# A change to a kernel

A Trainium2 kernel in raw Bass. Each change is traced through the code before it is run; then its result is given, and at the end why.

## The inputs

From the reference program:

~~~python
kernel_name = 'mk_seq_preln_d2_jaxref_r8_ab8d63'
~~~

The reference program's inputs, by name, type and shape:

~~~text
L0_attn_x: float32 [1, 1024, 256]
L0_attn_Wq: float32 [256, 256]
L0_attn_Wk: float32 [256, 256]
L0_attn_Wv: float32 [256, 256]
L0_attn_Wo: float32 [256, 256]
L0_ffn_w_gate_up: float32 [2048, 256]
L0_ffn_w_down: float32 [256, 1024]
L1_attn_wq: float32 [256, 2048]
L1_attn_wk: float32 [256, 512]
L1_attn_wv: float32 [256, 512]
L1_attn_wo: float32 [2048, 256]
L1_ffn_w_fc: float32 [1024, 256]
L1_ffn_w_proj: float32 [256, 1024]
~~~

## The kernel

This version passes the check below. Parts that the changes do not touch are left out, as marked.

~~~python
from contextlib import ExitStack
import concourse.bass as bass
from concourse import mybir
F32 = mybir.dt.float32
F32R = mybir.dt.float32r
F16 = mybir.dt.float16
BF16 = mybir.dt.bfloat16
ALU = mybir.AluOpType
ACT = mybir.ActivationFunctionType
AX = mybir.AxisListType
P = 128
BANK = 512
LN_EPS = 1e-5
BIT_EPS = 1e-6
Q_B = 128.0
MASKED = -1e30
def transformer_program(nc, x_in, wq_a, wk_a, wv_a, wo_a, w_gate_up, w_down,
                        wq_b, wk_b, wv_b, wo_b, w_fc, w_proj, cos_in, sin_in, out):
    T, C = x_in.shape[1], x_in.shape[2]
    NT = T // P
    KC = C // P
    F = w_down.shape[1]
    NF = F // P
    HEAD = 64
    NG = wk_b.shape[1] // HEAD
    NH = wq_b.shape[1] // HEAD
    assert NH == 4 * NG and T == 1024 and C == 256 and F == 1024
    base = (nc.sbuf_base + 31) // 32 * 32
    def sb(name, kb, shape, dt):
        return nc.alloc_sbuf_tensor_at(name, [P] + shape, dt, offset=base + int(kb * 1024))
    x = sb("x", 0, [NT, C], F32)
    xnT_hi = sb("xnT_hi", 8, [KC, T], F32R)
# ... lines 33 to 64 left out
    above = sb("above", 202, [2 * F], F16)
    tern = sb("tern", 56, [2, 2 * F], F16)
    fcT = sb("fcT", 96.5, [NF, KC, P], F16)
    pjT = sb("pjT", 100.5, [KC, NF, P], F16)
    rope_nat = sb("rope_nat", 34, [T], F32)
    cs = sb("cs", 38, [NT, P], F32)
    wv_nat = sb("wv_nat", 42, [KC, NG * HEAD], F32)
    wv_diag = sb("wv_diag", 54, [P], F32)
    wv_hi = sb("wv_hi", 46, [KC, NG * HEAD], F32R)
    wv_lo = sb("wv_lo", 50, [KC, NG * HEAD], F32R)
    v_hi = sb("v_hi", 80, [NT, NG, HEAD + 1], F16)
    v_lo = sb("v_lo", 88.25, [NT, NG * HEAD], F16)
    KQ = 5 * HEAD
    wkq_hi = sb("wkq_hi", 64.5, [KC, KQ], F32R)
    wkq_lo = sb("wkq_lo", 67, [KC, KQ], F32R)
    wo_nat = sb("wo_nat", 69.5, [2, C], F32)
    wo_hi = sb("wo_hi", 71.5, [2, C], F32R)
    wo_lo = sb("wo_lo", 73.5, [2, C], F32R)
    wkq_nat = sb("wkq_nat", 75.5, [KC, KQ], F32)
    t_cos = [sb(f"t_cos{b}", 35 + 1.25 * b, [5, HEAD], F32) for b in range(2)]
    t_sin = [sb(f"t_sin{b}", 124 + 1.25 * b, [5, HEAD], F32) for b in range(2)]
    roped = sb("roped", 112, [NT, 3 * P], F32)
    k_hi = [sb(f"k_hi{b}", 138 + 8 * b, [T], F32R) for b in range(2)]
    k_lo = [sb(f"k_lo{b}", 142 + 8 * b, [T], F32R) for b in range(2)]
    q_hi = [sb(f"q_hi{p}", 154 + 8 * p, [T], F32R) for p in range(2)]
    q_lo = [sb(f"q_lo{p}", 158 + 8 * p, [T], F32R) for p in range(2)]
    probs = [sb(f"probs{b}", 42 + 9 * b, [18 * P], F32) for b in range(2)]
    p16_hi = [sb(f"p16_hi{b}", 186 + 9 * b, [18 * P], F16) for b in range(2)]
    p16_lo = [sb(f"p16_lo{b}", 190.5 + 9 * b, [18 * P], F16) for b in range(2)]
    pT_hi = [sb(f"pT_hi{b}", kb, [18, P], F16) for b, kb in enumerate((26, 30.5, 104.5))]
    pT_lo = [sb(f"pT_lo{b}", kb, [18, P], F16) for b, kb in enumerate((60, 128, 132.5))]
    o32 = [sb(f"o32{b}", kb, [4, HEAD], F32) for b, kb in enumerate((109.5, 110.5, 78, 79))]
    oT_hi = sb("oT_hi", 170, [2, T], F32R)
    oT_lo = sb("oT_lo", 178, [2, T], F32R)
    scratch = [sb(f"scratch{b}", 139 + 0.5 * b, [P], F32) for b in range(5)]
    y = sb("y", 26, [NT, C], F32)
# ... lines 101 to 107 left out
    bit = sb("bit", 164, [11, NT], F32)
    def col(i, n=1):
        return small[:, i:i + n]
    neg_half = col(0)
    abs_sum = col(1, 2)
    gam = col(3, 2)
    thr = col(5, 2)
    nthr = col(7, 2)
    ngam = col(9, 2)
    wv_max = col(11)
    v_inv = col(13)
    v_scale = col(14)
    wv_all = col(15)
    nmax = small[:, 28:36]
    s_nmax = col(20, 2)
    s_scaled = col(22, 2)
    s_sum = col(24, 2)
    s_rec = col(26, 2)
    lrec = small[:, 44:52].rearrange("p (s u) -> p s u", s=2)
    def mean_of(st, i):
        return moments[:, st, 2 * i:2 * i + 1]
    with ExitStack() as ctx:
        PS = ctx.enter_context(nc.psum_tensor("PS", [P, 8 * BANK], F32))
        def bank(b, n=1):
            return PS[:, b * BANK:(b + n) * BANK]
        def two_chunks(b):
            return bank(b, 2).rearrange("p (m n) -> p m n", m=2)[:, :, 0:C]
        def sem(name):
            return ctx.enter_context(nc.semaphore(name))
# ... lines 137 to 169 left out
        above_done, tern_done = sem("above_done"), sem("tern_done")
        ternT_landed = sem("ternT_landed")
        wv_max_done, wv_all_done, v_scale_done = sem("wv_max_done"), sem("wv_all_done"), sem("v_scale_done")
        wv_diag_done, wv_spread_done = sem("wv_diag_done"), sem("wv_spread_done")
        wv_hi_done, wv_lo_done = sem("wv_hi_done"), sem("wv_lo_done")
        v_done, v_hi_done, v_lo_done = sem("v_done"), sem("v_hi_done"), sem("v_lo_done")
        csT_done, cs_kept = sem("csT_done"), sem("cs_kept")
        wkq_hi_done, wkq_split = sem("wkq_hi_done"), sem("wkq_split")
        wo_hi_done, wo_split = sem("wo_hi_done"), sem("wo_split")
        roped_raw, rope_mul, rope_added = sem("roped_raw"), sem("rope_mul"), sem("rope_added")
        qkT_done, qk_hi_done, qk_lo_done = sem("qkT_done"), sem("qk_hi_done"), sem("qk_lo_done")
        scores_done, nmax_done, exp_done = sem("scores_done"), sem("nmax_done"), sem("exp_done")
        p_hi_done, p_lo_done = sem("p_hi_done"), sem("p_lo_done")
# ... lines 183 to 196 left out
        def rows(w):
            return w.rearrange("(c p) n -> p c n", p=P)
        STEPS = 8 * NG
        PV_LAG = 3
        def of_step(G):
            g, n = G // 8, G % 8
            return g, n, n // 4, n % 4
        def blocks(G, part):
            r = G % 4
            return 4 - r if part else 5 + r
        def q_tile(G, part):
            return blocks(G, part) - 1
        def part_cols(G, part):
            n = 2 * blocks(G, 0)
            return slice(n, 18) if part else slice(0, n)
        JOBS = {0: ("q1t0", "q1t1", "r0"), 1: ("r1", "r2", "ot2"), 2: ("r3", "r4", ""), 3: ("ot3", "r5", "r6"),
                4: ("kt0", "wo0", "r7"), 5: ("", "wo1", "kt1"), 6: ("q0t0", "wo2", "q0t1"), 7: ("ot0", "wo3", "ot1")}
        def owner(G, name):
            g = G // 8
            if name[:2] == "wo" or name in ("ot2", "ot3"):
                return g - 1
            return g if name[:2] in ("ot", "q1") else g + 1
        def job(G, slot):
            if not 0 <= G < STEPS:
                return ""
            name = JOBS[G % 8][slot]
            return name if name and 0 <= owner(G, name) < NG else ""
        RING = []
        for G in range(STEPS):
            RING += [(G, job(G, 0))] if job(G, 0) else []
            RING += [(G, "pv")] if G >= PV_LAG else []
            RING += [(G, job(G, slot)) for slot in (1, 2) if job(G, slot)]
        RING += [(STEPS, "pv"), (STEPS + 1, "pv"), (STEPS + 1, "ot2"), (STEPS + 2, "pv"), (STEPS + 2, "ot3")]
        def side_bank(G, name):
            return 6 + RING.index((G, name)) % 2
        def qk_index(G, name):
            gg = owner(G, name)
            return {"q1t": 4 + 6 * gg, "kt": 6 * gg, "q0t": 2 + 6 * gg}[name[:-1]] + int(name[-1])
        HALVES = [slice(0, BANK), slice(BANK, 2 * BANK)]
        V_BANK = [0, 1, 6, 7, 0, 1, 2, 3]
        SCORE_BANK = ((0, 2), (4, 5))
        Q_SCALE = HEAD ** -0.5
        def both_heads(part):
            first, second = SCORE_BANK[part]
            return bank(first, 2 * (second - first)).rearrange("p (a n) -> p a n", a=2)
        def o_cols(oT, m):
            o = oT[:, m // 2, :]
            if m % 2:
                return o.rearrange("p (a n) -> p a n", a=4)[:, 0::3, :]
            return o[:, 2 * P:6 * P].rearrange("p (a n) -> p a n", a=2)
        block = ctx.enter_context(nc.Block())
        @block.sync
        def _(sp):
# ... lines 250 to 264 left out
            def load_wkq(g):
                sp.dma_start(wkq_nat[:, :, 0:HEAD], rows(wk_b)[:, :, g * HEAD:(g + 1) * HEAD]).then_inc(wkq_landed, 16)
                sp.dma_start(wkq_nat[:, :, HEAD:KQ],
                             rows(wq_b)[:, :, 4 * g * HEAD:4 * (g + 1) * HEAD]).then_inc(wkq_landed, 16)
            def load_wo(g):
                sp.dma_start(wo_nat[:], wo_b[2 * g * P:2 * (g + 1) * P, :].rearrange("(c p) n -> p c n", p=P))\
                  .then_inc(wo_landed, 16)
# ... lines 272 to 274 left out
            sp.dma_start(fcT[:].rearrange("p b q n -> p (b q) n"), tern[:, 0, :], transpose=True)\
              .then_inc(ternT_landed, 16)
            sp.dma_start(pjT[:].rearrange("p c i n -> p (c i) n"), tern[:, 1, :], transpose=True)\
              .then_inc(ternT_landed, 16)
            sp.wait_ge(wkq_split, 1)
            load_wkq(1)
            sp.wait_ge(ternT_landed, 32)
            def transpose_hi(G):
                sp.wait_ge(p_hi_done, 2 * G + 2)
                sp.dma_start(pT_hi[G % 3][:], p16_hi[G % 2][:], transpose=True).then_inc(pT_hi_landed[G % 3], 16)
            def transpose_lo(G):
                sp.wait_ge(p_lo_done, 2 * G + 2)
                sp.dma_start(pT_lo[G % 3][:], p16_lo[G % 2][:], transpose=True).then_inc(pT_lo_landed[G % 3], 16)
# ... lines 288 to 317 left out
            def rstd_pair(st, j, eps):
                v = moments[:, st, 4 * j + 1:4 * j + 4:2]
                pool.wait_ge(moments_done, st * NT + 2 * j + 2)
                nc.gpsimd.tensor_scalar(v, v, eps, None, ALU.add).then_inc(var_eps_done, 1)
                pool.wait_ge(var_eps_done, 4 * st + j + 1)
                nc.gpsimd.tensor_tensor(v, v, neg_half.broadcast_to([P, 2]), ALU.pow).then_inc(rstd_done, 1)
# ... lines 324 to 347 left out
            def rstd(st, i, eps):
                v = moments[:, st, 2 * i + 1:2 * i + 2]
                pool.wait_ge(moments_done, st * NT + i + 1)
                nc.gpsimd.tensor_scalar(v, v, eps, None, ALU.add).then_inc(var_eps_done, 1)
                pool.wait_ge(var_eps_done, (st - 1) * NT + i + 1)
                nc.gpsimd.tensor_tensor(v, v, neg_half, ALU.pow).then_inc(rstd_done, 1)
            def h_low(n):
                pool.wait_ge(h_hi_done, n + 1)
                nc.gpsimd.tensor_tensor(hT_lo[:, n, :], h32[:, n % 3, :], hT_hi[:, n, :].bitcast(F32),
                                        ALU.subtract).then_inc(h_lo_done, 1)
# ... lines 358 to 361 left out
            def split_wkq_low(g):
                pool.wait_ge(wkq_hi_done, g + 1)
                nc.gpsimd.tensor_tensor(wkq_lo[:], wkq_nat[:], wkq_hi[:].bitcast(F32),
                                        ALU.subtract).then_inc(wkq_split, 1)
            def split_wo_low(g):
                pool.wait_ge(wo_hi_done, g + 1)
                nc.gpsimd.tensor_tensor(wo_lo[:], wo_nat[:], wo_hi[:].bitcast(F32), ALU.subtract).then_inc(wo_split, 1)
            def rope_add(r):
                t, b = r % NT, r % 2
                pool.wait_ge(rope_mul, r + 1)
                both = [P, 2, HEAD]
                nc.gpsimd.tensor_tensor(roped[:, t, 0:P].rearrange("p (h d) -> p h d", h=2),
                                        t_cos[b][:, 0:1, :].broadcast_to(both),
                                        t_sin[b][:, 0:1, :].broadcast_to(both), ALU.add)
                nc.gpsimd.tensor_tensor(roped[:, t, P:3 * P], t_cos[b][:, 1:5, :].rearrange("p h d -> p (h d)"),
                                        t_sin[b][:, 1:5, :].rearrange("p h d -> p (h d)"),
                                        ALU.add).then_inc(rope_added, 1)
            def p_low(G, part):
                sl = part_cols(G, part)
                cols = slice(sl.start * P, sl.stop * P)
                pool.wait_ge(p_hi_done, 2 * G + part + 1)
                if G >= 2 and part == 0:
                    pool.wait_ge(pT_lo_landed[(G - 2) % 3], 16 * ((G - 2) // 3 + 1))
                nc.gpsimd.tensor_tensor(p16_lo[G % 2][:, cols], probs[G % 2][:, cols], p16_hi[G % 2][:, cols],
                                        ALU.subtract).then_inc(p_lo_done, 1)
# ... lines 387 to 410 left out
            def z_mean(t):
                pool.wait_ge(gelu_done, t + 1)
                nc.gpsimd.tensor_scalar(bit[:, 9, t:t + 1], bit[:, 8, t:t + 1], -1.0 / F, None,
                                        ALU.mult).then_inc(z_mean_done, 1)
            def z_rstd(t):
                v = bit[:, 10, t:t + 1]
                pool.wait_ge(z_squares_done, t + 1)
                nc.gpsimd.tensor_scalar(v, v, 1.0 / F, BIT_EPS, ALU.mult, ALU.add).then_inc(z_var_done, 1)
                pool.wait_ge(z_var_done, t + 1)
                nc.gpsimd.tensor_tensor(v, v, neg_half, ALU.pow).then_inc(z_rstd_done, 1)
# ... lines 421 to 426 left out
        def _(act):
            def x_high(st, hf, c, b):
                act.wait_ge(xT_done, 4 * st + 2 * hf + c + 1)
                dst = (yT_hi if st == 3 else xnT_hi)[:, c, hf * BANK:(hf + 1) * BANK]
                nc.scalar.copy(dst, bank(b)).then_inc(xT_hi_done, 1)
            def w_high(k):
                act.wait_ge(wT_done, k + 1)
                dst = wguT_hi[:, k % 2, (k // 2) * BANK:(k // 2 + 1) * BANK] if k < 8 else wdnT_hi[:, 2 * (k - 8):2 * (k - 7), :]
                src = bank(4 + k % 4) if k < 8 else bank(4 + k % 4).rearrange("p (i n) -> p i n", i=2)
                nc.scalar.copy(dst, src).then_inc(wT_hi_done, 1)
# ... lines 437 to 445 left out
            for m in range(KC):
                act.wait_ge(soft_dve, 2)
                nc.scalar.activation(attn_a[:, m, :], bank(m)[:, 0:C], ACT.Exp,
                                     bias=s_scaled[:, m:m + 1], scale=8 ** -0.5,
                                     accum_out=s_sum[:, m:m + 1]).then_inc(soft_act, 1)
            x_high(0, 1, 1, 7)
            for k in range(3):
# ... lines 453 to 459 left out
            for k in range(5, 8):
                w_high(k)
            nc.scalar.activation(col(61), s_sum[:, 0:1], ACT.Silu)
            for c in range(KC):
                x_high(1, 0, c, 4 + c)
# ... lines 465 to 488 left out
            def split_wkq_high(g):
                act.wait_ge(wkq_landed, 32 * (g + 1))
                if g:
                    act.wait_ge(roped_raw, NT * g)
                nc.scalar.copy(wkq_hi[:], wkq_nat[:]).then_inc(wkq_hi_done, 1)
            def split_wo_high(g):
                act.wait_ge(wo_landed, 16 * (g + 1))
                if g:
                    act.wait_ge(x_added, 8 + 4 * g)
                nc.scalar.copy(wo_hi[:], wo_nat[:]).then_inc(wo_hi_done, 1)
            def v_high(t):
                act.wait_ge(v_done, t + 1)
                act.wait_ge(v_scale_done, 3)
                nc.scalar.activation(v_hi[:, t, :, 0:HEAD], bank(V_BANK[t]).rearrange("p (g d) -> p g d", g=NG),
                                     ACT.Copy, scale=v_scale).then_inc(v_hi_done, 1)
            def qk_high(which, par, half, b, index):
                act.wait_ge(qkT_done, index + 1)
                if which == "k":
                    nc.scalar.copy(k_hi[par][:, HALVES[half]], bank(b)).then_inc(qk_hi_done, 1)
                else:
                    nc.scalar.mul(q_hi[par][:, HALVES[half]], bank(b), Q_SCALE).then_inc(qk_hi_done, 1)
            def oT_high(gg, m, b):
                act.wait_ge(oT_done, 4 * gg + m + 1)
                nc.scalar.copy(o_cols(oT_hi, m), bank(b).rearrange("p (a n) -> p a n", a=2)).then_inc(oT_hi_done, 1)
            def side(G, slot):
                name = job(G, slot)
                if name[:2] in ("q1", "q0"):
                    qk_high("q", int(name[1]), int(name[-1]), side_bank(G, name), qk_index(G, name))
                elif name[:2] == "kt":
                    qk_high("k", owner(G, name) % 2, int(name[-1]), side_bank(G, name), qk_index(G, name))
                elif name[:2] == "ot":
                    oT_high(owner(G, name), int(name[-1]), side_bank(G, name))
            def exp_unit(G, u):
                part, a = u // 2, u % 2
                w = blocks(G, part) * P
                start = part_cols(G, part).start * P + a * w
                act.wait_ge(nmax_done, 2 * G + part + 1)
                if G >= 2 and u == 0:
                    act.wait_ge(p_lo_done, 2 * (G - 2) + 2)
                src = SCORE_BANK[part][a] * BANK
                nc.scalar.activation(probs[G % 2][:, start:start + w], PS[:, src:src + w], ACT.Exp,
                                     bias=nmax[:, 4 * (G % 2) + u:4 * (G % 2) + u + 1]).then_inc(exp_done, 1)
            def p_high(G, part):
                sl = part_cols(G, part)
                cols = slice(sl.start * P, sl.stop * P)
                act.wait_ge(exp_done, 4 * G + 2 * part + 2)
                if G >= 2 and part == 0:
                    act.wait_ge(pT_hi_landed[(G - 2) % 3], 16 * ((G - 2) // 3 + 1))
                nc.scalar.copy(p16_hi[G % 2][:, cols], probs[G % 2][:, cols]).then_inc(p_hi_done, 1)
            split_wkq_high(0)
            for c in range(KC):
                x_high(2, 0, c, c)
            v_high(0)
            v_high(1)
            for c in range(KC):
                x_high(2, 1, c, 2 + c)
            for t in range(2, NT):
                v_high(t)
            qk_high("k", 0, 0, 4, 0)
            qk_high("q", 0, 0, 6, 1)
            qk_high("k", 0, 1, 5, 2)
            qk_high("q", 0, 1, 7, 3)
            split_wkq_high(1)
            for G in range(STEPS):
                g, n, p, r = of_step(G)
                side(G, 0)
                if G:
                    p_high(G - 1, 1)
                exp_unit(G, 0)
                exp_unit(G, 1)
                side(G, 1)
                exp_unit(G, 2)
                exp_unit(G, 3)
# ... lines 562 to 571 left out
            def z_high(t):
                act.wait_ge(zT_done, t + 1)
                nc.scalar.copy(zT_hi[:, t % 2], bank(4, 2).rearrange("p (i n) -> p i n", i=NF)).then_inc(zT_hi_done, 1)
            def gelu_of(t):
                act.wait_ge(fc_done, t + 1)
                if t >= 2:
                    act.wait_ge(z_squares_done, t - 1)
                nc.scalar.activation(gelu[:, t % 2, :], bank(2 * (t % 2), 2), ACT.Gelu, scale=bit[:, 3, t:t + 1],
                                     accum_out=bit[:, 8, t:t + 1]).then_inc(gelu_done, 1)
            def centre(t):
                act.wait_ge(z_mean_done, t + 1)
                if t >= 2:
                    act.wait_ge(zT_done, t - 1)
                nc.scalar.activation(z[:, t % 2, :], gelu[:, t % 2, :], ACT.Identity,
                                     bias=bit[:, 9, t:t + 1]).then_inc(z_centred, 1)
            def squares(t):
                if t:
                    act.wait_ge(z_squares_done, t)
                nc.scalar.activation(square[:], gelu[:, t % 2, :], ACT.Square, bias=bit[:, 9, t:t + 1],
                                     accum_out=bit[:, 10, t:t + 1]).then_inc(z_squares_done, 1)
# ... lines 592 to 607 left out
        def _(dve):
            def tile_moments(st, i):
                nc.vector.bn_stats(stats[:, 6 * i:6 * i + 6], x[:, i, :]).then_inc(stats_done, 1)
                dve.wait_ge(stats_done, st * NT + i + 1)
                nc.vector.bn_aggr(moments[:, st, 2 * i:2 * i + 2], stats[:, 6 * i:6 * i + 6]).then_inc(moments_done, 1)
            def normalise(st, i):
                dve.wait_ge(rstd_done, 4 * st + i // 2 + 1 if st < 2 else NT + i + 1)
                nc.vector.tensor_scalar(xn[:, i, :], x[:, i, :], mean_of(st, i), moments[:, st, 2 * i + 1:2 * i + 2],
                                        ALU.subtract, ALU.mult).then_inc(xn_done, 1)
            def x_low(st, hf, c, b):
                dve.wait_ge(xT_hi_done, 4 * st + 2 * hf + c + 1)
                sl = slice(hf * BANK, (hf + 1) * BANK)
                nc.vector.tensor_tensor(xnT_lo[:, c, sl], bank(b), xnT_hi[:, c, sl].bitcast(F32),
                                        ALU.subtract).then_inc(xT_lo_done, 1)
# ... lines 622 to 630 left out
            def w_low(k):
                dve.wait_ge(wT_hi_done, k + 1)
                if k < 8:
                    sl = slice((k // 2) * BANK, (k // 2 + 1) * BANK)
                    nc.vector.tensor_tensor(wguT_lo[:, k % 2, sl], bank(4 + k % 4), wguT_hi[:, k % 2, sl].bitcast(F32),
                                            ALU.subtract).then_inc(wT_lo_done, 1)
                else:
                    sl = slice(2 * (k - 8), 2 * (k - 7))
                    nc.vector.tensor_tensor(wdnT_lo[:, sl, :], bank(4 + k % 4).rearrange("p (i n) -> p i n", i=2),
                                            wdnT_hi[:, sl, :].bitcast(F32), ALU.subtract).then_inc(wT_lo_done, 1)
# ... lines 641 to 652 left out
            dve.wait_ge(soft_act, 2)
            nc.vector.reciprocal(s_rec, s_sum).then_inc(soft_dve, 1)
            dve.wait_ge(soft_dve, 3)
            for m in range(KC):
# ... lines 657 to 670 left out
            def add_pair(j, b, count):
                nc.vector.tensor_tensor(x[:, 2 * j:2 * j + 2, :], bank(b).rearrange("p (t n) -> p t n", t=2),
                                        x[:, 2 * j:2 * j + 2, :], ALU.add).then_inc(x_added, 1)
                dve.wait_ge(x_added, count)
            def mixed_add(j):
                dve.wait_ge(mixed_done, j + 1)
                add_pair(j, j, j + 1)
            def mixed_moments(j):
                tile_moments(1, 2 * j)
                tile_moments(1, 2 * j + 1)
            def mixed_pair(j):
                mixed_add(j)
                mixed_moments(j)
# ... lines 684 to 696 left out
            def h_tile(n):
                dve.wait_ge(silu_done, n + 1)
                if n >= 3:
                    dve.wait_ge(h_lo_done, n - 2)
                nc.vector.tensor_tensor(h32[:, n % 3, :], silu[:, n % 2, :], bank(2 * (n % 2) + 1),
                                        ALU.mult).then_inc(h_done, 1)
                dve.wait_ge(h_done, n + 1)
                nc.vector.tensor_copy(hT_hi[:, n, :], h32[:, n % 3, :]).then_inc(h_hi_done, 1)
            def add_down(j):
                dve.wait_ge(down_done, j + 1)
                add_pair(j, 4 + j, 4 + j + 1)
            def ternary(m):
                nat = ((wfc_nat, wpj_nat)[m])[:].rearrange("p a b -> p (a b)")
                if m:
                    dve.wait_ge(tern_done, 1)
                nc.vector.tensor_scalar(above[:], nat, thr[:, m:m + 1], None, ALU.is_gt).then_inc(above_done, 1)
                dve.wait_ge(above_done, m + 1)
                nc.vector.scalar_tensor_tensor(out=tern[:, m, :], in0=nat, scalar=nthr[:, m:m + 1], in1=above[:],
                                               op0=ALU.is_lt, op1=ALU.subtract).then_inc(tern_done, 1)
            for n in range(2 * NF):
# ... lines 717 to 747 left out
                if n == 10:
                    dve.wait_ge(wv_hi_done, 1)
                    nc.vector.tensor_tensor(wv_lo[:], wv_nat[:], wv_hi[:].bitcast(F32),
                                            ALU.subtract).then_inc(wv_lo_done, 1)
                if n == 11:
# ... lines 753 to 761 left out
                if n == 15:
                    normalise(2, 1)
                    normalise(2, 2)
                    normalise(2, 3)
            def v_low(t):
                dve.wait_ge(v_hi_done, t + 1)
                nc.vector.scalar_tensor_tensor(out=v_lo[:, t, :].rearrange("p (g d) -> p g d", g=NG),
                                               in0=bank(V_BANK[t]).rearrange("p (g d) -> p g d", g=NG),
                                               scalar=v_scale, in1=v_hi[:, t, :, 0:HEAD], op0=ALU.mult,
                                               op1=ALU.subtract).then_inc(v_lo_done, 1)
            def rope_products(r, b):
                t, d = r % NT, r % 2
                dve.wait_ge(roped_raw, r + 1)
                if r >= 2:
                    dve.wait_ge(rope_added, r - 1)
                heads = [P, 5, HEAD]
                raw = bank(b)[:, 0:KQ].rearrange("p (h d) -> p h d", h=5)
                nc.vector.tensor_tensor(t_cos[d][:], raw, cs[:, t, 0:HEAD].unsqueeze(1).broadcast_to(heads), ALU.mult)
                halves = [P, 5, 2, HEAD // 2]
                turned = bank(b)[:, 0:KQ].rearrange("p (h two d) -> p h two d", h=5, two=2)[:, :, ::-1, :]
                sines = cs[:, t, HEAD:P].rearrange("p (two d) -> p two d", two=2).unsqueeze(1).broadcast_to(halves)
                nc.vector.tensor_tensor(t_sin[d][:].rearrange("p h (two d) -> p h two d", two=2), turned, sines,
                                        ALU.mult).then_inc(rope_mul, 1)
            def qk_low(which, par, half, b, index):
                dve.wait_ge(qk_hi_done, index + 1)
                if which == "k":
                    nc.vector.tensor_tensor(k_lo[par][:, HALVES[half]], bank(b), k_hi[par][:, HALVES[half]].bitcast(F32),
                                            ALU.subtract).then_inc(qk_lo_done, 1)
                else:
                    nc.vector.scalar_tensor_tensor(out=q_lo[par][:, HALVES[half]], in0=bank(b), scalar=Q_SCALE,
                                                   in1=q_hi[par][:, HALVES[half]].bitcast(F32), op0=ALU.mult,
                                                   op1=ALU.subtract).then_inc(qk_lo_done, 1)
            add_down(2)
            tile_moments(2, 4)
# ... lines 796 to 802 left out
            normalise(2, 5)
            normalise(2, 6)
            normalise(2, 7)
            dve.wait_ge(cs_kept, 1)
            rope_products(0, 4)
            rope_products(1, 5)
            v_low(0)
            v_low(1)
            rope_products(2, 4)
            rope_products(3, 5)
            for c in range(KC):
                x_low(2, 1, c, 2 + c)
            v_low(2)
            v_low(3)
            rope_products(4, 4)
            rope_products(5, 5)
            v_low(4)
            v_low(5)
            rope_products(6, 4)
            rope_products(7, 5)
            v_low(6)
            v_low(7)
            qk_low("k", 0, 0, 4, 0)
            qk_low("q", 0, 0, 6, 1)
            qk_low("k", 0, 1, 5, 2)
            qk_low("q", 0, 1, 7, 3)
            def row_max(G, part):
                first = 4 * (G % 2) + 2 * part
                dve.wait_ge(scores_done, 2 * G + part + 1)
                nc.vector.tensor_reduce(nmax[:, first:first + 2], both_heads(part)[:, :, 0:blocks(G, part) * P],
                                        AX.X, ALU.max, negate=True).then_inc(nmax_done, 1)
            def normalise_o(G, b):
                o = bank(b)[:, 0:4 * (HEAD + 1)].rearrange("p (u d) -> p u d", u=4)
                dve.wait_ge(pv_done, G + 1)
                nc.vector.reciprocal(lrec[:, G % 2, :], o[:, :, HEAD]).then_inc(recip_done, 1)
                dve.wait_ge(recip_done, G + 1)
                nc.vector.tensor_tensor(o32[G % 4][:], o[:, :, 0:HEAD],
                                        lrec[:, G % 2, :].unsqueeze(2).broadcast_to([P, 4, HEAD]),
                                        ALU.mult).then_inc(norm_done, 1)
            def oT_low(gg, m, b):
                dve.wait_ge(oT_hi_done, 4 * gg + m + 1)
                nc.vector.tensor_tensor(o_cols(oT_lo, m), bank(b).rearrange("p (a n) -> p a n", a=2),
                                        o_cols(oT_hi, m).bitcast(F32), ALU.subtract).then_inc(oT_lo_done, 1)
            def add_out(count, j, b):
                dve.wait_ge(wo_done, count)
                nc.vector.scalar_tensor_tensor(out=x[:, 2 * j:2 * j + 2, :],
                                               in0=bank(b).rearrange("p (t n) -> p t n", t=2), scalar=v_inv,
                                               in1=x[:, 2 * j:2 * j + 2, :], op0=ALU.mult,
                                               op1=ALU.add).then_inc(x_added, 1)
            def side(G, slot):
                name = job(G, slot)
                if name[:2] in ("q1", "q0"):
                    qk_low("q", int(name[1]), int(name[-1]), side_bank(G, name), qk_index(G, name))
                elif name[:2] == "kt":
                    qk_low("k", owner(G, name) % 2, int(name[-1]), side_bank(G, name), qk_index(G, name))
                elif name[:2] == "ot":
                    oT_low(owner(G, name), int(name[-1]), side_bank(G, name))
                elif name[:2] == "wo":
                    j = int(name[-1])
                    add_out(4 * owner(G, name) + j + 1, j, side_bank(G, name))
                elif name[:1] == "r":
                    rope_products(NT * owner(G, name) + int(name[-1]), side_bank(G, name))
            for G in range(STEPS):
                side(G - 1, 2)
                row_max(G, 0)
                side(G, 0)
                if G >= PV_LAG:
                    normalise_o(G - PV_LAG, side_bank(G, "pv"))
                row_max(G, 1)
                side(G, 1)
            side(STEPS - 1, 2)
            for G in range(STEPS, STEPS + PV_LAG):
                normalise_o(G - PV_LAG, side_bank(G, "pv"))
                if G == STEPS + 1:
                    oT_low(NG - 1, 2, side_bank(G, "ot2"))
                if G == STEPS + 2:
                    oT_low(NG - 1, 3, side_bank(G, "ot3"))
            ADDS = 8 + 4 * (NG - 1)
            steps = [0]
            def step(ins):
                steps[0] += 1
                ins.then_inc(bit_step, 1)
                dve.wait_ge(bit_step, steps[0])
# ... lines 886 to 905 left out
            def y_low(hf):
                for c in range(KC):
                    dve.wait_ge(xT_hi_done, 12 + 2 * hf + c + 1)
                    sl = slice(hf * BANK, (hf + 1) * BANK)
                    nc.vector.scalar_tensor_tensor(out=yT_lo[:, c, sl], in0=bank(4 + 2 * hf + c), scalar=-Q_B,
                                                   in1=yT_hi[:, c, sl], op0=ALU.max,
                                                   op1=ALU.subtract).then_inc(xT_lo_done, 1)
# ... lines 913 to 923 left out
            def z_low(t):
                dve.wait_ge(zT_hi_done, t + 1)
                nc.vector.scalar_tensor_tensor(out=zT_lo[:, t % 2], in0=bank(4, 2).rearrange("p (i n) -> p i n", i=NF),
                                               scalar=-Q_B, in1=zT_hi[:, t % 2], op0=ALU.max,
                                               op1=ALU.subtract).then_inc(zT_lo_done, 1)
            def result(t):
                dve.wait_ge(z_rstd_done, t + 1)
                step(nc.vector.tensor_scalar(bit[:, 7, t:t + 1], bit[:, 5, t:t + 1], bit[:, 10, t:t + 1],
                                             ngam[:, 1:2], ALU.mult, ALU.mult))
                dve.wait_ge(pj_done, t + 1)
                nc.vector.scalar_tensor_tensor(out=x[:, t, :], in0=bank(6 + t % 2)[:, 0:C], scalar=bit[:, 7, t:t + 1],
                                               in1=x[:, t, :], op0=ALU.mult, op1=ALU.add).then_inc(result_done, 1)
# ... lines 936 to 951 left out
        def _(pe):
            def product(dst, pairs):
                for n, (lhsT, rhs) in enumerate(pairs):
                    last = nc.tensor.matmul(dst, lhsT, rhs, start=n == 0, stop=n == len(pairs) - 1)
                return last
            def three(lhs, rhs):
                return [(lhs[0], rhs[0]), (lhs[1], rhs[0]), (lhs[0], rhs[1])]
            def x_transposes(st, hf, first_bank):
                src = y if st == 3 else xn
                for c in range(KC):
                    for q in range(4):
                        i = 4 * hf + q
                        if c == 0 and st == 1:
                            pe.wait_ge(xn_done, NT + i + 1)
                        elif c == 0 and st > 1:
                            pe.wait_ge(y_done if st == 3 else xn_done, (0 if st == 3 else st * NT) + i + 1)
                        last = nc.tensor.transpose(bank(first_bank + 2 * hf + c)[:, q * P:(q + 1) * P],
                                                   src[:, i, c * P:(c + 1) * P], identf[:])
                    last.then_inc(xT_done, 1)
# ... lines 971 to 997 left out
            def chain(dst_bank, lhs, rhs):
                for m in range(KC):
                    product(bank(dst_bank + m)[:, 0:C],
                            [(lhs[:, c, m * P:(m + 1) * P], rhs[:, c, :]) for c in range(KC)]).then_inc(chain_pe, 1)
# ... lines 1002 to 1077 left out
            for n in range(2 * NF):
                gate_up(n)
                if n == 1:
                    x_transposes(1, 1, 4)
                if 3 <= n < 7:
                    w_transposes(5 + n)
# ... lines 1084 to 1102 left out
            down(2)
            x_transposes(2, 0, 0)
            down(3)
            def rope_project(r, b):
                if r % NT == 0:
                    pe.wait_ge(wkq_split, r // NT + 1)
                tok = slice((r % NT) * P, (r % NT + 1) * P)
                product(bank(b)[:, 0:KQ], [pr for c in range(KC) for pr in
                                           three((xnT_hi[:, c, tok], xnT_lo[:, c, tok]),
                                                 (wkq_hi[:, c, :], wkq_lo[:, c, :]))]).then_inc(roped_raw, 1)
            def values(t):
                tok = slice(t * P, (t + 1) * P)
                product(bank(V_BANK[t]), [pr for c in range(KC) for pr in
                                          three((xnT_hi[:, c, tok], xnT_lo[:, c, tok]),
                                                (wv_hi[:, c, :], wv_lo[:, c, :]))]).then_inc(v_done, 1)
            def qk_transposes(which, gg, half, b):
                first = {"k": 0, "q0": P, "q1": 2 * P}[which]
                pe.wait_ge(rope_added, NT * gg + 4 * (half + 1))
                for q in range(4):
                    last = nc.tensor.transpose(bank(b)[:, q * P:(q + 1) * P], roped[:, 4 * half + q, first:first + P],
                                               identf[:])
                last.then_inc(qkT_done, 1)
            pe.wait_ge(xT_lo_done, 10)
            rope_project(0, 4)
            rope_project(1, 5)
            pe.wait_ge(wv_lo_done, 1)
            values(0)
            values(1)
            pe.wait_ge(rope_mul, 1)
            rope_project(2, 4)
            pe.wait_ge(rope_mul, 2)
            rope_project(3, 5)
            x_transposes(2, 1, 0)
            values(2)
            values(3)
            pe.wait_ge(xT_lo_done, 12)
            pe.wait_ge(rope_mul, 3)
            rope_project(4, 4)
            pe.wait_ge(rope_mul, 4)
            rope_project(5, 5)
            pe.wait_ge(v_lo_done, 2)
            values(4)
            values(5)
            pe.wait_ge(rope_mul, 5)
            rope_project(6, 4)
            pe.wait_ge(rope_mul, 6)
            rope_project(7, 5)
            values(6)
            values(7)
            pe.wait_ge(rope_mul, 7)
            qk_transposes("k", 0, 0, 4)
            pe.wait_ge(v_lo_done, 3)
            qk_transposes("q0", 0, 0, 6)
            pe.wait_ge(rope_mul, 8)
            qk_transposes("k", 0, 1, 5)
            pe.wait_ge(v_lo_done, 4)
            qk_transposes("q0", 0, 1, 7)
            pe.wait_ge(v_lo_done, NT)
            pe.wait_ge(masks_ready, 1)
            def scores(G, part):
                g, n, p, r = of_step(G)
                if n == 0 and part == 0:
                    pe.wait_ge(qk_lo_done, 6 * g + 4)
                if n == 4 and part == 0:
                    pe.wait_ge(qk_lo_done, 6 * g + 6)
                if G:
                    pe.wait_ge(exp_done, 4 * (G - 1) + 2 * part + 2)
                i, width = q_tile(G, part), blocks(G, part) * P
                rows_of = (slice(0, HEAD), slice(HEAD, P))
                q_cols = slice(i * P, (i + 1) * P)
                for c0 in range(0, width, BANK):
                    w = min(width - c0, BANK)
                    cols = slice(c0, c0 + max(w, 256))
                    dst = [bank(SCORE_BANK[part][a] + c0 // BANK)[:, 0:max(w, 256)] for a in range(2)]
                    pairs = ((q_hi[p], k_hi[g % 2]), (q_lo[p], k_hi[g % 2]), (q_hi[p], k_lo[g % 2]))
                    for m, (q, k) in enumerate(pairs):
                        if m == 2 and c0 + w == width:
                            for picked, masked in zip(pick_rows, mask_rows):
                                for a in range(2):
                                    nc.tensor.matmul(dst[a][:, w - P:w], picked[rows_of[a], :], masked[rows_of[a], :],
                                                     start=False, stop=False, skip_group_check=True)
                        for a in range(2):
                            last = nc.tensor.matmul(dst[a], q[rows_of[a], q_cols], k[rows_of[a], cols],
                                                    start=m == 0, stop=m == 2)
                last.then_inc(scores_done, 1)
            def pv(G, b):
                g, buf, turn = G // 8, G % 3, G // 3 + 1
                o = bank(b)
                first = True
                for pT, landed in ((pT_hi, pT_hi_landed), (pT_lo, pT_lo_landed)):
                    pe.wait_ge(landed[buf], 16 * turn)
                    for part in range(2):
                        n, c = blocks(G, part), part_cols(G, part).start
                        for a in range(2):
                            u = (2 * part + a) * (HEAD + 1)
                            for j in range(n):
                                p_block = pT[buf][:, c + a * n + j, :]
                                last = nc.tensor.matmul(o[:, u:u + HEAD + 1], p_block, v_hi[:, j, g, :], start=first,
                                                        stop=False, skip_group_check=True)
                                first = False
                                if pT is pT_hi:
                                    nc.tensor.matmul(o[:, u:u + HEAD], p_block, v_lo[:, j, g * HEAD:(g + 1) * HEAD],
                                                     start=False, stop=False, skip_group_check=True)
                last.then_inc(pv_done, 1)
            def o_transposes(gg, m, b):
                pe.wait_ge(norm_done, 8 * gg + 2 * m + 2)
                tiles = sorted((q_tile(G, part), G, part) for G in (8 * gg + 2 * m, 8 * gg + 2 * m + 1)
                               for part in range(2))
                for at, (i, G, part) in enumerate(tiles):
                    o = o32[G % 4][:, 2 * part:2 * part + 2, :].rearrange("p u d -> p (u d)")
                    last = nc.tensor.transpose(bank(b)[:, at * P:(at + 1) * P], o, identf[:])
                last.then_inc(oT_done, 1)
            def out_project(gg, j, b):
                pe.wait_ge(wo_split, gg + 1)
                pe.wait_ge(oT_lo_done, 4 * gg + (3 if gg == NG - 1 and j in (1, 2) else 4))
                for t in (2 * j, 2 * j + 1):
                    tok = slice(t * P, (t + 1) * P)
                    last = product(bank(b)[:, (t % 2) * C:(t % 2 + 1) * C],
                                   [pr for p in range(2) for pr in
                                    three((oT_hi[:, p, tok], oT_lo[:, p, tok]), (wo_hi[:, p, :], wo_lo[:, p, :]))])
                last.then_inc(wo_done, 1)
            def emptied(G, name):
                if name == "pv":
                    pe.wait_ge(norm_done, G - PV_LAG + 1)
                elif name[:2] == "wo":
                    pe.wait_ge(x_added, 8 + 4 * owner(G, name) + int(name[-1]) + 1)
                elif name[:2] == "ot":
                    pe.wait_ge(oT_lo_done, 4 * (owner(G, name) if G < STEPS else NG - 1) + int(name[-1]) + 1)
                elif name[:1] == "r":
                    pe.wait_ge(rope_mul, NT * owner(G, name) + int(name[-1]) + 1)
                else:
                    pe.wait_ge(qk_lo_done, qk_index(G, name) + 1)
            def side(G, name):
                if not name:
                    return
                index = RING.index((G, name))
                if index >= 2:
                    emptied(*RING[index - 2])
                b = side_bank(G, name)
                if name == "pv":
                    pv(G - PV_LAG, b)
                elif name[:2] == "wo":
                    out_project(owner(G, name), int(name[-1]), b)
                elif name[:2] == "ot":
                    o_transposes(owner(G, name) if G < STEPS else NG - 1, int(name[-1]), b)
                elif name[:1] == "r":
                    rope_project(NT * owner(G, name) + int(name[-1]), b)
                else:
                    qk_transposes(name[:-2], owner(G, name), int(name[-1]), b)
            for G in range(STEPS):
                scores(G, 0)
                scores(G, 1)
                side(G, job(G, 0))
                if G >= PV_LAG:
                    side(G, "pv")
                side(G, job(G, 1))
                side(G, job(G, 2))
            side(STEPS, "pv")
            side(STEPS + 1, "pv")
            side(STEPS + 1, "ot2")
            pe.wait_ge(exp_done, 4 * STEPS)
            out_project(NG - 1, 1, 1)
            out_project(NG - 1, 2, 2)
            side(STEPS + 2, "pv")
            side(STEPS + 2, "ot3")
            out_project(NG - 1, 0, 0)
            out_project(NG - 1, 3, 3)
            x_transposes(3, 0, 4)
            def fc(t):
                if t == 0:
                    pe.wait_ge(ternT_landed, 32)
                if t >= 2:
                    pe.wait_ge(gelu_done, t - 1)
                elif t == 1:
                    pe.wait_ge(x_added, 8 + 4 * NG)
                pe.wait_ge(xT_lo_done, 14 if t < 4 else 16)
                tok = slice(t * P, (t + 1) * P)
                for n in range(2):
# ... lines 1281 to 1284 left out
            def z_transposes(t):
                pe.wait_ge(z_done, t + 1)
                if t >= 1:
                    pe.wait_ge(zT_lo_done, t)
                for i in range(NF):
                    last = nc.tensor.transpose(bank(4, 2)[:, i * P:(i + 1) * P], z[:, t % 2, i * P:(i + 1) * P],
                                               identf[:])
                last.then_inc(zT_done, 1)
            def pj(t):
                pe.wait_ge(zT_lo_done, t + 1)
                if t == 0:
                    pe.wait_ge(xT_lo_done, 16)
                if t >= 2:
                    pe.wait_ge(result_done, t - 1)
                product(bank(6 + t % 2)[:, 0:C], [(zT[:, t % 2, i, :], pjT[:, :, i, :])
                                                  for i in range(NF) for zT in (zT_hi, zT_lo)]).then_inc(pj_done, 1)
            fc(0)
            fc(1)
            x_transposes(3, 1, 4)
            for t in range(NT):
                if t + 2 < NT:
# ... lines 1306 to 1310 left out
_INS = ["L0_attn_x", "L0_attn_Wq", "L0_attn_Wk", "L0_attn_Wv", "L0_attn_Wo", "L0_ffn_w_gate_up", "L0_ffn_w_down",
        "L1_attn_wq", "L1_attn_wk", "L1_attn_wv", "L1_attn_wo", "L1_ffn_w_fc", "L1_ffn_w_proj"]
def rope_tables(tokens, head, heads):
    import numpy as np
    freqs = (np.float32(10000.0) ** (-np.arange(0, head, 2, dtype=np.float32) / np.float32(head))).astype(np.float32)
    theta = np.outer(freqs, np.arange(tokens, dtype=np.float32)).astype(np.float32)
    cos = np.cos(theta).astype(np.float32)
    sin = np.sin(theta).astype(np.float32)
    return (np.ascontiguousarray(np.concatenate([cos, cos] * heads)),
            np.ascontiguousarray(np.concatenate([-sin, sin] * heads)))
def kernel(**inputs):
# ... lines 1322 to 1329 left out
    args = [nc.dram_tensor(n, a.shape, _mybir.dt.from_np(a.dtype), kind="ExternalInput").ap() for n, a in arrays.items()]
    out = nc.dram_tensor("out_0", (1, 1024, 256), F32, kind="ExternalOutput").ap()
# ... lines 1332 to 1335 left out
~~~

## The check

Each version is built for the chip and then run in the instruction-level simulator with its race detector on. The run must end, and the outputs must be finite and agree with the reference within bounds. A version can fail by a data race, a semaphore race, a deadlock, NaN or inf, wrong values, a read of memory that it has not written, or a refusal by the build. The simulator fills memory that was never written with NaN and refuses most reads of bytes that still belong to an earlier tile.

## Change 1, to the kernel above

~~~diff
--- before.py
+++ after.py
@@ -209,17 +209,19 @@
         def part_cols(G, part):
             n = 2 * blocks(G, 0)
             return slice(n, 18) if part else slice(0, n)
+        RAMP_JOBS = {0: ("", "v6", "v7"), 1: ("r0", "q1t0", "q1t1"), 2: ("r1", "r2", ""), 3: ("r3", "r4", ""),
+                     4: ("kt0", "r5", "r6"), 5: ("", "r7", ""), 6: ("kt1", "q0t0", "q0t1"), 7: ("ot0", "", "ot1")}
         JOBS = {0: ("q1t0", "q1t1", "r0"), 1: ("r1", "r2", "ot2"), 2: ("r3", "r4", ""), 3: ("ot3", "r5", "r6"),
                 4: ("kt0", "wo0", "r7"), 5: ("", "wo1", "kt1"), 6: ("q0t0", "wo2", "q0t1"), 7: ("ot0", "wo3", "ot1")}
         def owner(G, name):
             g = G // 8
             if name[:2] == "wo" or name in ("ot2", "ot3"):
                 return g - 1
-            return g if name[:2] in ("ot", "q1") else g + 1
+            return g if name[:2] in ("ot", "q1") or name[:1] == "v" else g + 1
         def job(G, slot):
             if not 0 <= G < STEPS:
                 return ""
-            name = JOBS[G % 8][slot]
+            name = (JOBS if G >= 8 else RAMP_JOBS)[G % 8][slot]
             return name if name and 0 <= owner(G, name) < NG else ""
         RING = []
         for G in range(STEPS):
@@ -233,7 +235,7 @@
             gg = owner(G, name)
             return {"q1t": 4 + 6 * gg, "kt": 6 * gg, "q0t": 2 + 6 * gg}[name[:-1]] + int(name[-1])
         HALVES = [slice(0, BANK), slice(BANK, 2 * BANK)]
-        V_BANK = [0, 1, 6, 7, 0, 1, 2, 3]
+        V_BANK = [0, 1, 6, 3, 0, 7, 6, 7]
         SCORE_BANK = ((0, 2), (4, 5))
         Q_SCALE = HEAD ** -0.5
         def both_heads(part):
@@ -518,6 +520,8 @@
                     qk_high("k", owner(G, name) % 2, int(name[-1]), side_bank(G, name), qk_index(G, name))
                 elif name[:2] == "ot":
                     oT_high(owner(G, name), int(name[-1]), side_bank(G, name))
+                elif name[:1] == "v":
+                    v_high(int(name[-1]))
             def exp_unit(G, u):
                 part, a = u // 2, u % 2
                 w = blocks(G, part) * P
@@ -542,12 +546,15 @@
             v_high(1)
             for c in range(KC):
                 x_high(2, 1, c, 2 + c)
-            for t in range(2, NT):
-                v_high(t)
-            qk_high("k", 0, 0, 4, 0)
-            qk_high("q", 0, 0, 6, 1)
-            qk_high("k", 0, 1, 5, 2)
-            qk_high("q", 0, 1, 7, 3)
+            v_high(2)
+            qk_high("k", 0, 0, 7, 0)
+            qk_high("q", 0, 0, 2, 1)
+            v_high(3)
+            v_high(4)
+            nc.scalar.activation(col(60), s_sum[:, 0:1], ACT.Exp)
+            qk_high("k", 0, 1, 4, 2)
+            qk_high("q", 0, 1, 5, 3)
+            v_high(5)
             split_wkq_high(1)
             for G in range(STEPS):
                 g, n, p, r = of_step(G)
@@ -809,23 +816,21 @@
             v_low(0)
             v_low(1)
             rope_products(2, 4)
-            rope_products(3, 5)
             for c in range(KC):
                 x_low(2, 1, c, 2 + c)
+            rope_products(3, 5)
             v_low(2)
-            v_low(3)
             rope_products(4, 4)
             rope_products(5, 5)
-            v_low(4)
-            v_low(5)
+            qk_low("k", 0, 0, 7, 0)
+            qk_low("q", 0, 0, 2, 1)
             rope_products(6, 4)
             rope_products(7, 5)
-            v_low(6)
-            v_low(7)
-            qk_low("k", 0, 0, 4, 0)
-            qk_low("q", 0, 0, 6, 1)
-            qk_low("k", 0, 1, 5, 2)
-            qk_low("q", 0, 1, 7, 3)
+            v_low(3)
+            v_low(4)
+            qk_low("k", 0, 1, 4, 2)
+            qk_low("q", 0, 1, 5, 3)
+            v_low(5)
             def row_max(G, part):
                 first = 4 * (G % 2) + 2 * part
                 dve.wait_ge(scores_done, 2 * G + part + 1)
@@ -862,6 +867,8 @@
                     add_out(4 * owner(G, name) + j + 1, j, side_bank(G, name))
                 elif name[:1] == "r":
                     rope_products(NT * owner(G, name) + int(name[-1]), side_bank(G, name))
+                elif name[:1] == "v":
+                    v_low(int(name[-1]))
             for G in range(STEPS):
                 side(G - 1, 2)
                 row_max(G, 0)
@@ -1128,36 +1135,33 @@
             pe.wait_ge(wv_lo_done, 1)
             values(0)
             values(1)
+            x_transposes(2, 1, 0)
             pe.wait_ge(rope_mul, 1)
             rope_project(2, 4)
             pe.wait_ge(rope_mul, 2)
             rope_project(3, 5)
-            x_transposes(2, 1, 0)
             values(2)
-            values(3)
             pe.wait_ge(xT_lo_done, 12)
             pe.wait_ge(rope_mul, 3)
             rope_project(4, 4)
             pe.wait_ge(rope_mul, 4)
             rope_project(5, 5)
-            pe.wait_ge(v_lo_done, 2)
-            values(4)
-            values(5)
+            qk_transposes("k", 0, 0, 7)
+            qk_transposes("q0", 0, 0, 2)
             pe.wait_ge(rope_mul, 5)
             rope_project(6, 4)
             pe.wait_ge(rope_mul, 6)
             rope_project(7, 5)
-            values(6)
-            values(7)
+            values(3)
+            pe.wait_ge(v_lo_done, 1)
+            values(4)
             pe.wait_ge(rope_mul, 7)
-            qk_transposes("k", 0, 0, 4)
-            pe.wait_ge(v_lo_done, 3)
-            qk_transposes("q0", 0, 0, 6)
+            qk_transposes("k", 0, 1, 4)
             pe.wait_ge(rope_mul, 8)
-            qk_transposes("k", 0, 1, 5)
-            pe.wait_ge(v_lo_done, 4)
-            qk_transposes("q0", 0, 1, 7)
-            pe.wait_ge(v_lo_done, NT)
+            qk_transposes("q0", 0, 1, 5)
+            pe.wait_ge(qk_lo_done, 1)
+            values(5)
+            pe.wait_ge(v_lo_done, 5)
             pe.wait_ge(masks_ready, 1)
             def scores(G, part):
                 g, n, p, r = of_step(G)
@@ -1222,7 +1226,9 @@
                                     three((oT_hi[:, p, tok], oT_lo[:, p, tok]), (wo_hi[:, p, :], wo_lo[:, p, :]))])
                 last.then_inc(wo_done, 1)
             def emptied(G, name):
-                if name == "pv":
+                if name[:1] == "v":
+                    pe.wait_ge(v_lo_done, int(name[-1]) + 1)
+                elif name == "pv":
                     pe.wait_ge(norm_done, G - PV_LAG + 1)
                 elif name[:2] == "wo":
                     pe.wait_ge(x_added, 8 + 4 * owner(G, name) + int(name[-1]) + 1)
@@ -1238,8 +1244,12 @@
                 index = RING.index((G, name))
                 if index >= 2:
                     emptied(*RING[index - 2])
+                elif name == "v7":
+                    pe.wait_ge(v_lo_done, 6)
                 b = side_bank(G, name)
-                if name == "pv":
+                if name[:1] == "v":
+                    values(int(name[-1]))
+                elif name == "pv":
                     pv(G - PV_LAG, b)
                 elif name[:2] == "wo":
                     out_project(owner(G, name), int(name[-1]), b)
~~~

### Trace

1. Hunks in order.
 - Tables: `RAMP_JOBS` replaces `JOBS` for G below 8. `v6`/`v7` become jobs of G=0, `r0`, `q1t0`, `q1t1` move to G=1, and the later `r` and `kt`/`q0t` jobs shift. `owner` gets a "v" case.
 - `V_BANK` becomes `[0, 1, 6, 3, 0, 7, 6, 7]`.
 - ScalarE: `side` gains `v_high`; the lead-in is reordered with new banks 7, 2, 4, 5; an `Exp` writes `col(60)`.
 - VectorE: the lead-in is reordered; `side` gains `v_low`.
 - TensorE: `x_transposes(2, 1, 0)` moves earlier; values and transposes are interleaved with new waits.
 - TensorE `emptied` and `side` gain "v" cases; `v7` waits `v_lo_done` 6.

2. Ring and names. `v_lo` and `v_hi` hold NG*64 values per token tile and a bank holds 512 fp32, so NG=8 and STEPS=64. RING opens (0,v6), (0,v7), (1,r0), (1,q1t0), (1,q1t1). `side_bank` gives 6, 7, 6, 7, 6, which matches `V_BANK[6]=6` and `V_BANK[7]=7`. The name "pv" starts with "p", so the new "v" tests do not catch it. Closed.

3. Are the lead-in banks free when rewritten?
 - Banks 2 and 3 (`x_transposes(2,1,0)`) are read by `x_low(2,1,c)`. `pe.wait_ge(xT_lo_done, 12)` stands before q0 into bank 2 and `values(3)` into bank 3.
 - Bank 7 for k half 0 follows `add_down(3)`, which precedes the last normalise on VectorE; TensorE has waited `xn_done` 24 for that.
 - Bank 0 for `values(4)` waits `v_lo_done` 1.
 - Banks 4 and 5 for the second halves wait `rope_mul` 7 and 8.
 - Bank 7 for `values(5)` waits `qk_lo_done` 1.
 - Banks 0 to 5 for scores(0): `v_lo_done` 5 covers v4 in bank 0 and v3 in bank 3, and `qk_lo_done` 4 covers banks 2, 4, 5.
 - `v6` into bank 6 has v2 behind it, covered by `v_lo_done` 5; `v7` into bank 7 waits `v_lo_done` 6.
 All closed.

4. Does the lead-in deadlock? TensorE produces v2, r4, r5, k0, q0, r6, r7, v3, v4, k1, q1, v5. ScalarE consumes v2, k0, q0, v3, v4, k1, q1, v5 in the same relative order. VectorE does v2, r4, r5, k0, q0, r6, r7, v3, v4, k1, q1, v5. The TensorE waits `rope_mul` 5 to 8, `v_lo_done` 1 and `qk_lo_done` 1 each name something VectorE reaches without a later TensorE product. At G=0, `v_high(6)` follows `exp_unit(0,1)`, and TensorE issues v6 after scores(0,1) with no wait that depends on ScalarE's later work. No cycle appears in the printed lines.

5. The added `nc.scalar.activation(col(60), s_sum[:, 0:1], ACT.Exp)`: `col(61)` is already used, so column 60 is in bounds. `s_sum` was written earlier by this engine's accumulator. It is a sum of at most 256 exponentials, so a value above 88 would overflow; the printed inputs do not fix that value. The result has no printed reader. Left as a small doubt.

6. What do `values(6)` and `values(7)` read, now that they run inside the attention loop? The operands are `xnT_hi`, `xnT_lo`, `wv_hi[:, c, :]` and `wv_lo[:, c, :]`. The question is whether those bytes are still theirs at G=0.
 - `wv_hi = sb("wv_hi", 46, [KC, NG * HEAD], F32R)` is 2*512*4 = 4096 bytes, so 46 to 50 KiB.
 - `wv_lo` is at 50, so 50 to 54 KiB.
 - `probs` is `sb(f"probs{b}", 42 + 9 * b, [18 * P], F32)`, 9216 bytes each: probs0 spans 42 to 51 KiB, probs1 spans 51 to 60 KiB.
 probs0 covers all of `wv_hi` and the first KiB of `wv_lo`; probs1 covers the rest of `wv_lo`.

7. When is probs0 first written? ScalarE at G=0 runs `side(0,0)` (empty), `exp_unit(0,0)`, `exp_unit(0,1)`, then `side(0,1)` = `v_high(6)`, then `exp_unit(0,2)` and `exp_unit(0,3)`. With r=0, part 0 has 5 blocks, so w=640, or 2560 bytes. Unit 0 writes 42 to 44.5 KiB. Unit 1 writes 44.5 to 47 KiB, so 46 to 47 KiB lies on `wv_hi` chunk 0, columns 0 to 255. Units 2 and 3 have 4 blocks (512 columns, 2 KiB each): 47 to 49 and 49 to 51 KiB.

8. Does anything order these writes against the reads? `exp_unit(0,1)` waits only `nmax_done` 1. That follows `row_max(0,0)`, which follows `scores_done` 1, the increment on the last matmul of `scores(0,0)`. TensorE then issues `scores(0,1)` and only afterwards `values(6)`. `side` for `v6` has index 0, so it makes no wait, and no wait in `values` names `exp_done`. So the write of 46 to 47 KiB and the read of `wv_hi` by `values(6)` are unordered both ways. The Trainium skill's architecture page says the engines run in parallel and synchronise only through semaphores, and that unsynchronised access to the same memory is a hazard.

9. Could a later wait shelter `values(7)`? `v7` waits `v_lo_done` 6, met by `v_low(5)` before the loop. `exp_unit(0,2)` runs after `v_high(6)`, which waits `v_done` 7 and so orders only `values(6)`. `exp_unit(0,2)` waits `nmax_done` 2 besides, and overwrites 47 to 49 KiB while `values(7)` may still be to come. In the earlier version all eight `values` stood ahead of `scores(0,0)` on TensorE, whose completion order then protected the weights; the move removes that. Where the exp lands first, values 6 and 7 are also built from probabilities.

10. Another place: `roped`. At G=1 `r0` now precedes `q1t0`. `rope_add(8)` waits `rope_mul` 9 and writes `roped[:, 0, :]`, while `q1t0` reads `roped[:, 0, 2P:3P]` after waiting `rope_added` 4 and `v_lo_done` 8. The printed lines order neither first. The GpSimd loop that calls `rope_add` is left out and could order it through `p_low`, so this one stays possible only.

11. Weighing. The bank moves and waits of the lead-in hold. The overlap of probs0 with `wv_hi` and `wv_lo` follows from printed offsets, sizes and waits and holds on every schedule; wrong numbers would be its consequence, and the race detector should meet the unordered accesses first. The `roped` reordering is a second, less certain race. The forecast is a data race in SBUF between `exp_unit(0, ·)` and `values(6)`/`values(7)`.

Verdict before the run: it fails with a data race (chance of passing: 3 in 100).

### Result

The version failed with a data race.

~~~text
RaceCondition: Single-core race (core 0)
WRITE(probs0_116) without proper synchronization with prior op READ(wv_hi_93) which is PE instruction #708, but this WRITE is only synchronized with PE instructions through #690.
Prior Instruction I-4983 :  PE Matmult out=[dt.float32@PS_set+3584:[[4096, 128], [1, 512]]] in=[dt.float32r@wv_hi_93_set:[[1024, 128], [1, 512]], dt.float32r@xnT_lo_51_set+896:[[2048, 128], [1, 128]]] start_tensor_calc=False stop_tensor_calc=False tile_size=(128, 128) tile_position=(0, 0) 
Current Instruction I-1461 : ACT Activation wait:S[nmax_done]>=1 out=[dt.float32@probs0_116_set+640:[[2304, 128], [1, 640]]] in=[dt.float32@PS_set+1024:[[4096, 128], [1, 640]], dt.float32@small_59_set+29:[[64, 128], [1, 1]], 1, 0] func=ActivationFunctionType.Exp  update:S[exp_done]++1
~~~

## Trying a fix

Steps 6 to 8 found it: the WRITE at probs0+640 is `exp_unit(0, 1)`; PE #708 is its unordered READ of wv_hi. That exp must wait for `v_done` 8; only values(6) and values(7) remain then. Step 10's `roped` slip is mended by putting `r0` after both q1 jobs.

~~~diff
--- before.py
+++ after.py
@@ -210,5 +210,5 @@
             n = 2 * blocks(G, 0)
             return slice(n, 18) if part else slice(0, n)
-        RAMP_JOBS = {0: ("", "v6", "v7"), 1: ("r0", "q1t0", "q1t1"), 2: ("r1", "r2", ""), 3: ("r3", "r4", ""),
+        RAMP_JOBS = {0: ("", "v6", "v7"), 1: ("q1t0", "q1t1", "r0"), 2: ("r1", "r2", ""), 3: ("r3", "r4", ""),
                      4: ("kt0", "r5", "r6"), 5: ("", "r7", ""), 6: ("kt1", "q0t0", "q0t1"), 7: ("ot0", "", "ot1")}
         JOBS = {0: ("q1t0", "q1t1", "r0"), 1: ("r1", "r2", "ot2"), 2: ("r3", "r4", ""), 3: ("ot3", "r5", "r6"),
@@ -528,4 +528,6 @@
                 start = part_cols(G, part).start * P + a * w
                 act.wait_ge(nmax_done, 2 * G + part + 1)
+                if G == 0 and u == 1:
+                    act.wait_ge(v_done, NT)
                 if G >= 2 and u == 0:
                     act.wait_ge(p_lo_done, 2 * (G - 2) + 2)
~~~

Unit 0 ends below `wv_hi`; every later exp stands behind the new wait. No cycle follows: `values(7)` waits only `v_lo_done` 6, reached before the loop, and `scores(0, 1)` needs no exp. With `r0` last, `rope_add(8)` follows both q1 transposes through `roped_raw` and `rope_mul`. The risk left is the unprinted GpSimd loop, if it assumes other slots, and the Exp into `col(60)`. A pass is likely. Chance of passing: 83 in 100.

The patched version passed the check.

The run confirms that the patched version builds and agrees with the reference; it was not run on a chip. The `v_done` wait cures the race the message names, and `v6` and `v7` stay in the loop. The overlap that the wait takes away is the fault itself: `exp_unit(0, 1)`, `exp_unit(0, 2)` and `exp_unit(0, 3)` each write bytes that both products read. "That exp must wait" is too strong: placing `probs` and the weights on separate bytes would also do, if there is room for them. No run tested the `r0` hunk alone, so nothing shows that step 10's order was the "slip" the try calls it.

## Why change 1 failed

The rule is that accesses by different engines to the same SBUF bytes, at least one of them a write, need an order made by a semaphore or a chain of them. The Trainium skill's architecture page says that engines synchronise only through semaphores and that unsynchronised concurrent access is a hazard. Before the change all `values` stood ahead of `scores(0, 0)` on TensorE, so the chain through `scores_done` and `nmax_done` covered the weights. A chip can overwrite the weights too; not run.

The trace in hindsight. Steps 6 to 8 decided it: offsets, the 46 to 47 KiB overlap, and the single `nmax_done` wait. The message's read has `xnT_lo_51_set+896`, token tile 7, and `PS_set+3584`, bank 7, so it is `values(7)`, which step 9 also follows, rather than `values(6)`.

One detail of step 2 is false: `v_hi` is `[NT, NG, HEAD + 1]`, so it holds NG*65 values per token tile, of which `v_high` writes NG*64; NG=8 stands.

Step 3 rested on left-out lines for `add_down(3)`. Step 5's doubt about `Exp` into `col(60)` is settled for these inputs: the patched version keeps that line and passes.

Step 10's `roped` order stays open for the failing version, because the GpSimd loop is left out. The patched version does not have it: `q1t0` and `q1t1` precede `r0` on TensorE, and `rope_add(8)` waits on `r0`'s `rope_mul`.

To carry over. When an instruction is moved past the point where another engine's start used to imply it had finished, list the bytes of its operands. For every write to a buffer placed over them, check that a wait or a chain of waits covers the new position.
